# A change to a kernel

A Trainium2 kernel in raw Bass. Each change is traced through the code before it is run; then its result is given, and at the end why.

## The inputs

The reference program's inputs, by name, type and shape:

~~~text
L0_attn_x: float32 [2, 512, 512]
L0_attn_in_proj_w: float32 [18560, 512]
L0_attn_conv_w: float32 [10240, 1, 4]
L0_attn_conv_b: float32 [10240]
L0_attn_dt_bias: float32 [128]
L0_attn_A_log: float32 [128]
L0_attn_D: float32 [128]
L0_attn_norm_w: float32 [8192]
L0_attn_out_proj_w: float32 [512, 8192]
L0_ffn_W: float32 [512, 512]
L0_ffn_b: float32 [512]
L0_ffn_A: float32 [16, 16, 512]
L0_ffn_B: float32 [16, 512, 16]
L0_ffn_probs: float32 [16]
~~~

## The kernel

This version passes the check below. Parts that the changes do not touch are left out, as marked.

~~~python
from contextlib import ExitStack
import numpy as np
import concourse.bass as bass
from concourse import mybir
F32 = mybir.dt.float32
F32R = mybir.dt.float32r
ALU = mybir.AluOpType
ACT = mybir.ActivationFunctionType
BATCH, SEQ, HID = 2, 512, 512
HEADS, HEAD_DIM, STATE, GROUPS, TAPS = 128, 64, 128, 8, 4
INTER = HEADS * HEAD_DIM
P = 128
CHUNKS = SEQ // P
KT = HID // P
UNITS = INTER // GROUPS // P
PAIR = P // HEAD_DIM
GH = HEADS // GROUPS
TILES = 2 + 2 * UNITS
B_TILE, C_TILE = 4, 5
X_TILE = [2 * q if q < 2 else 2 * q + 2 for q in range(UNITS)]
CONVS = 2 + UNITS
CONV_OF = {t: m for m, t in enumerate(sorted([B_TILE, C_TILE] + X_TILE))}
STEPS = BATCH * GROUPS
NORM_EPS = 1e-5
DT_MAX = 100.0
MASKED = -1e30
RAW, SPLIT, OUT_RAW = 6, 3, 4
def reached(eng, semaphore, value):
# ... lines 29 to 74 stand in the diff
        sb = lambda name, shape, dt=F32: ctx.enter_context(nc.sbuf_tensor(name, shape, dt))
        sem = lambda name: ctx.enter_context(nc.semaphore(name))
        xt = sb("xt", [P, TB, HID])
        xn = sb("xn", [P, 2, HID])
# ... lines 79 to 85 stand in the diff
        big = lambda name: sb(name, [P, TB, P])
        z, small, one_plus, logged, dt, sum_a, sum_b, grown, decay = (
            big(n) for n in ("z", "small", "one_plus", "logged", "dt", "sum_a", "sum_b", "grown", "decay"))
        chunk_decay = sb("chunk_decay", [P, BATCH, CHUNKS])
# ... lines 90 to 96 stand in the diff
        dve, act = sem("dve"), sem("act")
        std_ready, xn_ready, turned, high_ready, low_ready = (
            sem(n) for n in ("std_ready", "xn_ready", "turned", "high_ready", "low_ready"))
        wdt_ready, dt_product, abs_ready, exp_ready, one_ready, log_ready = (
            sem(n) for n in ("wdt_ready", "dt_product", "abs_ready", "exp_ready", "one_ready", "log_ready"))
        a_ready, sums_ready, grown_ready, dt_ready = (
            sem(n) for n in ("a_ready", "sums_ready", "grown_ready", "dt_ready"))
        table_turned, table_ready, lora_ready, lora_product = (
            sem(n) for n in ("table_turned", "table_ready", "lora_ready", "lora_product"))
        stats_ready = sem("stats_ready")
        block = ctx.enter_context(nc.Block())
        @block.sync
        def _(sp):
            for b in range(BATCH):
                tb = slice(b * CHUNKS, (b + 1) * CHUNKS)
                sp.dma_start(xt[:, tb], x_tokens[:, tb]).then_inc(x_in[b], 16)
            sp.dma_start(dtb[:], dt_bias).then_inc(small_in, 16)
            sp.dma_start(alog[:], a_log).then_inc(small_in, 16)
            sp.dma_start(wdt[:].rearrange("p k f -> p (k f)"), w_dt).then_inc(small_in, 16)
            sp.dma_start(la[:], lora_a.rearrange("(k p) d -> p k d", p=P)).then_inc(dense_in, 16)
            sp.dma_start(lb[:], lora_b.rearrange("(k p) d -> p k d", p=P)).then_inc(dense_in, 16)
# ... lines 118 to 127 stand in the diff
              .then_inc(stored, 16)
            sp.wait_ge(grown_ready, 1)
            sp.dma_start(by_head(grown_dram), grown[:].rearrange("p (b c) l -> p b (c l)", b=BATCH))\
              .then_inc(stored, 16)
            sp.wait_ge(grown_ready, 2)
            sp.dma_start(chunk_dram.rearrange("(b g) (h c) -> (g h) b c", b=BATCH, c=CHUNKS), chunk_decay[:])\
              .then_inc(stored, 16)
            for kind in range(3):
                sp.wait_ge(table_ready, 2 * (kind + 1))
                for b in range(BATCH):
                    halves = table_dram[b * 2 * GROUPS:(b + 1) * 2 * GROUPS]
# ... lines 139 to 145 stand in the diff
            pool.memset(ident[:], 0.0).then_inc(ident_ready, 1)
            pool.memset(mean_col[:], 1.0 / (INTER // GROUPS)).then_inc(ident_ready, 1)
            pool.memset(eps_col[:], NORM_EPS).then_inc(ident_ready, 1)
            pool.wait_ge(ident_ready, 1)
            pool.affine_select(out=ident[:], in_=ident[:], compare_op=ALU.not_equal, fill=1.0, base=0,
                               pattern=[[-1, P]], channel_multiplier=1).then_inc(ident_ready, 1)
        @block.tensor
        def _(pe):
            pe.wait_ge(ident_ready, 4)
            for tb in range(TB):
                pe.wait_ge(xn_ready, tb + 1)
                if tb >= 4:
                    pe.wait_ge(low_ready, tb - 3)
                for k in range(KT):
# ... lines 160 to 166 stand in the diff
                    pe.matmul(bank[4 + b][:], wdt_high[:, k], low[:, k], start=False, stop=False)
                    mm = pe.matmul(bank[4 + b][:], wdt_low[:, k], high[:, k], start=False, stop=(k == KT - 1))
                mm.then_inc(dt_product, 1)
            pe.wait_ge(lora_ready, ER)
            for k in range(KT):
                for r in range(ER):
                    mm = pe.matmul(bank[k][:], la[:, r, k * P:(k + 1) * P], lb[:, r], start=(r == 0), stop=(r == ER - 1))
                mm.then_inc(lora_product, 1)
            pe.wait_ge(abs_ready, 1)
            for kind, (src, ready, count) in enumerate(((dt, dt_ready, 1), (sum_b, sums_ready, 1),
                                                       (decay, grown_ready, 3))):
                pe.wait_ge(ready, count)
                for b in range(BATCH):
                    to = bank[(4 + 2 * kind + b) % 8]
                    if kind == 2:
                        pe.wait_ge(lora_ready, ER + KT)
                    for c in range(CHUNKS):
                        mm = pe.transpose(to[:, c * P:(c + 1) * P], src[:, b * CHUNKS + c], ident[:])
                    mm.then_inc(table_turned, 1)
        @block.scalar
        def _(s):
            s.wait_ge(small_in, 48)
            s.activation(wdt_high[:], wdt[:], ACT.Copy).then_inc(wdt_ready, 1)
            s.wait_ge(ident_ready, 4)
            for b in range(BATCH):
                s.wait_ge(stats_ready, b + 1)
# ... lines 193 to 199 stand in the diff
            s.activation(a_neg[:], alog[:], ACT.Exp).then_inc(a_ready, 1)
            s.wait_ge(one_ready, 1)
            s.activation(small[:], z[:], ACT.Abs).then_inc(abs_ready, 1)
            s.wait_ge(abs_ready, 1)
            s.activation(small[:], small[:], ACT.Exp, scale=-1.0).then_inc(exp_ready, 1)
            s.wait_ge(one_ready, 2)
            s.activation(logged[:], one_plus[:], ACT.Ln).then_inc(log_ready, 1)
            s.wait_ge(sums_ready, 1)
            s.activation(grown[:], sum_b[:], ACT.Exp).then_inc(grown_ready, 1)
            s.wait_ge(grown_ready, 1)
            s.activation(chunk_decay[:].rearrange("p b c -> p (b c)"), grown[:, :, P - 1], ACT.Copy)\
             .then_inc(grown_ready, 1)
            for i in range(TB):
                last = s.activation(decay[:, i], sum_b[:, i], ACT.Exp, bias=sum_b[:, i, P - 1:P], scale=-1.0)
            last.then_inc(grown_ready, 1)
        @block.vector
        def _(v):
            done = [0]
            def link(op):
                done[0] += 1
                op.then_inc(dve, 1)
                v.wait_ge(dve, done[0])
            for b in range(BATCH):
                v.wait_ge(x_in[b], 16)
                for tb in range(b * CHUNKS, (b + 1) * CHUNKS):
                    link(v.bn_stats(stats[:, tb], xt[:, tb]))
                    last = v.bn_aggr(moments[:, tb], stats[:, tb])
                    if tb % CHUNKS < CHUNKS - 1:
                        link(last)
                last.then_inc(stats_ready, 1)
            v.wait_ge(stats_ready, 2)
            v.wait_ge(std_ready, 2)
            link(v.reciprocal(rstd[:], std[:]))
            v.wait_ge(small_in, 48)
# ... lines 234 to 240 stand in the diff
                                high[:, :, at].bitcast(F32), ALU.subtract).then_inc(low_ready, 1)
            for tb in range(TB):
                if tb >= 2:
                    v.wait_ge(turned, tb - 1)
                v.tensor_scalar(xn[:, tb % 2], xt[:, tb], moments[:, tb, 0:1], rstd[:, tb:tb + 1],
                                ALU.subtract, ALU.mult).then_inc(xn_ready, 1)
# ... lines 247 to 282 left out
            for k in range(KT):
                v.wait_ge(lora_product, k + 1)
                v.tensor_tensor(dense[:, k], bank[k][:], wd[:, k], ALU.add).then_inc(lora_ready, 1)
            for i in range(3 * BATCH):
                kind, b = i // BATCH, i % BATCH
# ... lines 288 to 295 stand in the diff
    state_bank = bank[6]
    carry_bank = bank[7]
    out_banks = (diag_bank[0], diag_bank[1], carry_bank, state_bank)
    LATER = CHUNKS - 1
    H_SLOTS = 4
    with ExitStack() as ctx:
        sb = lambda name, shape, dt=F32: ctx.enter_context(nc.sbuf_tensor(name, shape, dt))
        sem = lambda name: ctx.enter_context(nc.semaphore(name))
        raw = sb("raw", [P, RAW, KT, P])
        w_high, w_low = sb("w_high", [P, SPLIT, KT, P], F32R), sb("w_low", [P, SPLIT, KT, P], F32R)
# ... lines 306 to 308 left out
        sums = sb("sums", [P, 2, PAIR, CHUNKS, P])
        scores = sb("scores", [P, 2, PAIR, CHUNKS, P])
        grown = sb("grown_rows", [P, 2, LATER, P])
        gate = sb("gate", [P, H_SLOTS, SEQ])
        hs = sb("hs", [P, H_SLOTS, SEQ])
# ... lines 314 to 318 left out
        bc_conv = sb("bc_conv", [P, 2, SEQ])
# ... lines 320 to 326 left out
        raw_in = [sem(f"raw_in{i}") for i in range(RAW)]
        out_raw_in = [sem(f"out_raw_in{i}") for i in range(OUT_RAW)]
        sums_in = [sem(f"sums_in{i}") for i in range(2)]
# ... lines 330 to 336 stand in the diff
         diag_done, states_added, state_link, state_ready, carried, skip_added, carry_scaled, y_sum, y_ready,
         y_high_ready, y_low_ready, squared, out_high_ready, out_low_ready) = (
            sem(n) for n in ("gate_ready", "hs_ready", "turned", "xdt_ready", "xdecay_ready", "diff_ready",
                             "masked", "exp_ready", "scores_ready", "diag_done", "states_added", "state_link",
                             "state_ready", "carried", "skip_added", "carry_scaled", "y_sum", "y_ready",
                             "y_high_ready", "y_low_ready", "squared", "out_high_ready", "out_low_ready"))
        square_added = sem("square_added")
        bc_silu, b_turned, b_tok_ready, bc_product, bc_ready, var_done, std_ready, rstd_ready = (
# ... lines 345 to 350 stand in the diff
            if u is None:
                return []
            x = X_TILE[u[2]]
            return [(u[0], u[1], t) for t in ([B_TILE, C_TILE] if bc and u[2] == 2 else []) + [x, x + 1]]
# ... lines 355 to 358 left out
        HALF = UNITS // 2
# ... lines 360 to 363 left out
        def _(sp):
# ... lines 365 to 380 left out
            def body(this, nxt):
                for j in range(UNITS):
# ... lines 383 to 397 left out
                    if u := unit(this, nxt, j + 1):
                        step, g, q = u
                        reached(sp, y_sum, step * UNITS + q - 1)
                        rows = grown_dram[step * UNITS + q].rearrange("(r n) -> r n", r=PAIR)
                        for r in range(PAIR):
                            sp.dma_start(grown[r * HEAD_DIM:(r + 1) * HEAD_DIM, q % 2].rearrange("p c l -> p (c l)"),
                                         rows[r, P:].partition_broadcast(HEAD_DIM)).then_inc(grown_in[q % 2], 16)
                    if u := unit(this, nxt, j + 3):
                        step, g, q = u
                        reached(sp, out_low_ready, step * UNITS + q + 1 - OUT_RAW)
# ... lines 408 to 436 stand in the diff
                reached(pe, w_low_ready, n + 1)
                last, before = (step, t - 3) if t >= 3 else (step - 1, t - 3 + TILES)
                if before in CONV_OF:
# ... lines 440 to 457 stand in the diff
                        pe.wait_ge(xdecay_ready, u + 1)
                        reached(pe, state_ready, u)
                        if j == 0:
                            pe.wait_ge(b_tok_ready, step + 1)
                            reached(pe, mixed_ready, CHUNKS * step)
                        for c in range(LATER):
                            mm = pe.matmul(state_bank[:, c * P:(c + 1) * P], b_tok[:, c],
                                           xdecay[:, s, c].rearrange("p r d -> p (r d)"), start=True, stop=True)
                        mm.then_inc(states_added, 1)
# ... lines 467 to 469 left out
                        for c in range(CHUNKS):
                            for r in range(PAIR):
                                mm = pe.matmul(diag_bank[s][r * HEAD_DIM:(r + 1) * HEAD_DIM, c * P:(c + 1) * P],
# ... lines 473 to 479 stand in the diff
                        reached(pe, xdt_ready, u)
                        if ahead[2] == 1:
                            pe.wait_ge(bc_ready, ahead[0] + 1)
                        for c in range(CHUNKS):
                            mm = pe.transpose(turn_bank[:, c * P:(c + 1) * P], hs[:, s, c * P:(c + 1) * P], ident[:])
                        mm.then_inc(turned, 1)
                    if now:
# ... lines 487 to 490 left out
                        for c in range(LATER):
                            mm = pe.matmul(carry_bank[:, c * P:(c + 1) * P], state[:, c].rearrange("p r d -> p (r d)"),
                                           c_feat[:, (c + 1) * P:(c + 2) * P], start=True, stop=True)
                        mm.then_inc(carried, 1)
                def out_product(c):
                    step = this[0]
                    for q in range(UNITS):
# ... lines 498 to 500 left out
                        at = slice(c * P, (c + 1) * P)
                        pe.matmul(out_banks[c][:], y_high[:, q, at], out_high[:, q], start=(q == 0), stop=False)
                        pe.matmul(out_banks[c][:], y_high[:, q, at], out_low[:, q], start=False, stop=False)
                        mm = pe.matmul(out_banks[c][:], y_low[:, q, at], out_high[:, q], start=False,
# ... lines 505 to 512 stand in the diff
                    pe.wait_ge(square_added, (this[0] + 1) * (UNITS - 1))
                    for c in range(CHUNKS):
                        mm = pe.matmul(state_bank[:, 2 * c:2 * c + 2], square_sum[:, c * P:(c + 1) * P], mean_col[:],
                                       start=True, stop=True)
                    mm.then_inc(var_done, 1)
                if nxt is not None:
                    pe.wait_ge(bc_silu, 2 * nxt[0] + 2)
                    pe.wait_ge(xdt_ready, nxt[0] * UNITS + 1)
                    for c in range(LATER):
                        mm = pe.transpose(turn_bank[:, c * P:(c + 1) * P], b_feat[:, c * P:(c + 1) * P], ident[:])
# ... lines 523 to 526 left out
                if nxt is not None:
                    pe.wait_ge(b_tok_ready, nxt[0] + 1)
                    for c in range(CHUNKS):
                        at = slice(c * P, (c + 1) * P)
                        mm = pe.matmul(turn_bank[:, at], b_feat[:, at], c_feat[:, at], start=True, stop=True)
                    mm.then_inc(bc_product, 1)
                if this is not None:
                    pe.wait_ge(carry_scaled, (this[0] + 1) * UNITS)
                    out_product(2)
# ... lines 536 to 541 stand in the diff
                s.wait_ge(projected, step * TILES + t + 1)
                s.activation(dst, in_bank[t % 3][:], ACT.Identity, scale=tap[:, TAPS - 1:TAPS],
                             bias=tap[:, TAPS:TAPS + 1]).then_inc(tap0_ready, 1)
            def high_part(step, t):
                n = step * TILES + t
                s.wait_ge(raw_in[t % RAW], 16 * (step * (TILES // RAW) + t // RAW + 1))
                reached(s, projected, n + 1 - SPLIT)
                s.activation(w_high[:, t % SPLIT], raw[:, t % RAW], ACT.Copy).then_inc(w_high_ready, 1)
            def finish(step, q):
                u = step * UNITS + q
                s.wait_ge(y_ready, u + 1)
                reached(s, out_done, CHUNKS * step)
                s.activation(y_high[:, q], y[:, q % 2], ACT.Copy, scale=norm_col[:, q:q + 1]).then_inc(y_high_ready, 1)
                if q == 0:
                    reached(s, var_done, step)
                    s.activation(square_sum[:], y[:, 0], ACT.Square).then_inc(squared, 1)
                else:
                    reached(s, square_added, step * (UNITS - 1) + q - 1)
                    s.activation(squares[:], y[:, q % 2], ACT.Square).then_inc(squared, 1)
            def body(this, nxt):
# ... lines 562 to 610 left out
                if this is not None:
                    s.wait_ge(var_done, this[0] + 1)
                    s.activation(g_std[:], state_bank[:, 0:2 * CHUNKS:2], ACT.Sqrt, bias=eps_col[:])\
                     .then_inc(std_ready, 1)
                if nxt is not None:
# ... lines 616 to 621 stand in the diff
                n = step * CONVS + CONV_OF[t]
                if i == 1:
# ... lines 624 to 626 left out
                v.scalar_tensor_tensor(out=dst[:, i:], in0=in_bank[t % 3][:, 0:SEQ - i],
# ... lines 628 to 648 left out
            def carried_state(c, step, q):
# ... lines 650 to 657 left out
                for r in range(PAIR):
                    at = c * P + r * HEAD_DIM
                    op = v.scalar_tensor_tensor(
# ... lines 661 to 666 stand in the diff
                    if ahead:
                        step, g, q = ahead
# ... lines 669 to 671 left out
                        reached(v, diag_done, step * UNITS + q - 1)
# ... lines 673 to 721 left out
                if nxt is not None:
                    for i in range(1, TAPS):
                        tap(i, nxt[0], C_TILE, bc_conv[:, 1], tap_bc[:, 1])
                if this is not None:
                    v.wait_ge(std_ready, this[0] + 1)
                    reached(v, mixed_ready, this[0] * CHUNKS)
                    v.reciprocal(g_rstd[:], g_std[:]).then_inc(rstd_ready, 1)
                    v.wait_ge(rstd_ready, this[0] + 1)
# ... lines 730 to 743 stand in the diff
                n = step * TILES + t
                pool.wait_ge(w_high_ready, n + 1)
                pool.tensor_tensor(w_low[:, t % SPLIT], raw[:, t % RAW], w_high[:, t % SPLIT].bitcast(F32),
                                   ALU.subtract).then_inc(w_low_ready, 1)
# ... lines 748 to 756 left out
            def body(this, nxt):
                for j in range(UNITS):
                    now, ahead = unit(this, nxt, j), unit(this, nxt, j + 1)
                    splits = splits_of(this, nxt, j)
                    if ahead:
                        pool.wait_ge(diff_ready, ahead[0] * UNITS + ahead[2] + 1)
                    for step, g, t in splits[:1]:
                        low_part(step, t)
                    if ahead:
                        at = scores[:, ahead[2] % 2].rearrange("p r c l -> p (r c) l")
                        pool.affine_select(out=at, in_=at, compare_op=ALU.is_ge, fill=MASKED, base=0,
                                           pattern=[[0, PAIR * CHUNKS], [1, P]], channel_multiplier=-1)\
                            .then_inc(masked, 1)
                    if now and j > 0:
                        gated(now[0], j - 1)
                    for step, g, t in splits[1:]:
                        low_part(step, t)
                    if now:
                        pool.wait_ge(out_high_ready, now[0] * UNITS + j + 1)
                        pool.tensor_tensor(out_low[:, j], out_raw[:, j % OUT_RAW], out_high[:, j].bitcast(F32),
                                           ALU.subtract).then_inc(out_low_ready, 1)
                    if now and j > 1:
                        add_squares(now[0], j - 1)
                    if ahead:
                        step, g, q = ahead
                        pool.wait_ge(xdt_ready, step * UNITS + q + 1)
                        reached(pool, states_added, step * UNITS + q - 1)
                        col = table_of(DECAY, q)[:, :, 0:LATER].rearrange("p r c -> p c r")
                        pool.tensor_tensor(xdecay[:, q % 2], xdt[:, q % 2, 0:LATER],
                                           col.unsqueeze(3).to_broadcast([P, LATER, PAIR, HEAD_DIM]), ALU.mult)\
                            .then_inc(xdecay_ready, 1)
                if this is not None:
                    gated(this[0], UNITS - 1)
                if nxt is not None:
                    step, g, t = last_split(nxt)
                    low_part(step, t)
# ... lines 793 to 886 stand in the diff
    a = {k.removeprefix("L0_"): np.asarray(v) for k, v in inputs.items()}
    c = np.ascontiguousarray
    def tiles(w):
        return w.reshape(-1, P, KT, P).transpose(0, 3, 2, 1).reshape(-1, P, KT * P)
    w = tiles(a["attn_in_proj_w"])
    gates, xs, rest = w[:GROUPS * UNITS], w[GROUPS * UNITS:2 * GROUPS * UNITS], w[2 * GROUPS * UNITS:]
    units = np.stack([xs, gates], 1).reshape(GROUPS, 2 * UNITS, P, KT * P)
    w_in = np.concatenate([units[:, :B_TILE], rest[:GROUPS, None], rest[GROUPS:2 * GROUPS, None], units[:, B_TILE:]], 1)
# ... lines 895 to 898 left out
    unit_cols = cols.reshape(2 * GROUPS, UNITS // 2, P, -1).transpose(0, 2, 1, 3).reshape(2 * GROUPS, P, -1)
    conv_bc = np.stack([taps[nx:nx + GROUPS], taps[nx + GROUPS:]], 2).reshape(GROUPS, P, -1)
# ... lines 901 to 917 left out
~~~

## The check

Each version is built for the chip and then run in the instruction-level simulator with its race detector on. The run must end, and the outputs must be finite and agree with the reference within bounds. A version can fail by a data race, a semaphore race, a deadlock, NaN or inf, wrong values, a read of memory that it has not written, or a refusal by the build. The simulator fills memory that was never written with NaN and refuses most reads of bytes that still belong to an earlier tile.

## Change 1, to the kernel above

~~~diff
--- before.py
+++ after.py
@@ -29,46 +29,42 @@
     if not isinstance(value, int) or value > 0:
         eng.wait_ge(semaphore, value)
 def over_groups(eng, body):
-    body(None, (0, 0))
-    body((0, 0), (1, 1))
+    body(None, (0, 0, 0))
+    body((0, 0, 0), (1, 1, 0))
     with eng.Fori(1, GROUPS - 1) as i:
-        body((i, i), (i + 1, i + 1))
-    body((GROUPS - 1, GROUPS - 1), (GROUPS, 0))
+        body((i, i, 0), (i + 1, i + 1, 0))
+    body((GROUPS - 1, GROUPS - 1, 0), (GROUPS, 0, 1))
     with eng.Fori(GROUPS, STEPS - 1) as i:
-        body((i, i - GROUPS), (i + 1, i - (GROUPS - 1)))
-    body((STEPS - 1, GROUPS - 1), None)
+        body((i, i - GROUPS, 1), (i + 1, i - (GROUPS - 1), 1))
+    body((STEPS - 1, GROUPS - 1, 1), None)
 def unit(this, nxt, j):
     at = this if j < UNITS else nxt
     return None if at is None else (at[0], at[1], j % UNITS)
 def build(nc, x, w_in, w_dt, conv_bc, unit_cols, dt_bias, a_log, w_out, w_dense, lora_a, lora_b, probs,
           bias, out):
     scratch = lambda name, shape: nc.dram_tensor(name, shape, F32, kind="Internal").ap()
-    x_high_dram, x_low_dram = scratch("x_high_dram", [P, KT * SEQ]), scratch("x_low_dram", [P, KT * SEQ])
     sums_dram = scratch("sums_dram", [STEPS * UNITS, PAIR * SEQ])
     grown_dram = scratch("grown_dram", [STEPS * UNITS, PAIR * SEQ])
     table_dram = scratch("table_dram", [2 * STEPS, P, 3 * GH // 2 * CHUNKS])
     chunk_dram = scratch("chunk_dram", [STEPS, GH * CHUNKS])
-    mixed_dram = scratch("mixed_dram", [BATCH, P, CHUNKS * HID])
+    mixed_dram = scratch("mixed_dram", [P, CHUNKS * HID])
+    dense_dram = scratch("dense_dram", [P, KT * HID])
     x_tokens = x.rearrange("b (c p) d -> p (b c) d", p=P)
     out_tokens = out.rearrange("b (c p) d -> p (b c) d", p=P)
     with ExitStack() as ctx:
         sb = lambda name, shape, dt=F32: ctx.enter_context(nc.sbuf_tensor(name, shape, dt))
         bank = [ctx.enter_context(nc.psum_tensor(f"bank{i}", [P, 512], F32)) for i in range(8)]
-        x_high, x_low = sb("x_high", [P, KT, SEQ], F32R), sb("x_low", [P, KT, SEQ], F32R)
+        x_high, x_low = sb("x_high", [P, BATCH, KT, SEQ], F32R), sb("x_low", [P, BATCH, KT, SEQ], F32R)
         mixed = sb("mixed", [P, CHUNKS, HID])
-        dense = sb("dense", [P, KT, HID])
         ident = sb("ident", [P, P])
         mean_col = sb("mean_col", [P, 2])
         eps_col = sb("eps_col", [P, 1])
-        prologue(nc, bank, x_high, x_low, mixed, dense, ident, mean_col, eps_col, x_tokens, w_dt, dt_bias, a_log,
-                 w_dense, lora_a, lora_b, probs, x_high_dram, x_low_dram, sums_dram, grown_dram, table_dram,
-                 chunk_dram)
-        mixer(nc, bank, x_high, x_low, mixed, ident, mean_col, eps_col, x_tokens, w_in, conv_bc, unit_cols,
-              w_out, x_high_dram, x_low_dram, sums_dram, grown_dram, table_dram, chunk_dram, mixed_dram)
-        adapter(nc, bank, mixed, dense, ident, eps_col, bias, mixed_dram, out_tokens)
-def prologue(nc, bank, x_high, x_low, mixed, dense, ident, mean_col, eps_col, x_tokens, w_dt, dt_bias, a_log,
-             w_dense, lora_a, lora_b, probs, x_high_dram, x_low_dram, sums_dram, grown_dram, table_dram,
-             chunk_dram):
+        prologue(nc, bank, x_high, x_low, mixed, ident, mean_col, eps_col, x_tokens, w_dt, dt_bias, a_log, w_dense,
+                 lora_a, lora_b, probs, dense_dram, sums_dram, grown_dram, table_dram, chunk_dram)
+        mixer(nc, bank, x_high, x_low, mixed, ident, mean_col, eps_col, x_tokens, w_in, conv_bc, unit_cols, w_out,
+              bias, dense_dram, sums_dram, grown_dram, table_dram, chunk_dram, mixed_dram, out_tokens)
+def prologue(nc, bank, x_high, x_low, mixed, ident, mean_col, eps_col, x_tokens, w_dt, dt_bias, a_log, w_dense,
+             lora_a, lora_b, probs, dense_dram, sums_dram, grown_dram, table_dram, chunk_dram):
     TB = BATCH * CHUNKS
     ER = lora_a.shape[0] // P
     with ExitStack() as ctx:
@@ -79,7 +75,6 @@
         stats = sb("stats", [P, TB, 6])
         moments = sb("moments", [P, TB, 2])
         std, rstd = sb("std", [P, TB]), sb("rstd", [P, TB])
-        next_high, next_low = sb("next_high", [P, KT, SEQ], F32R), sb("next_low", [P, KT, SEQ], F32R)
         wdt = sb("wdt", [P, KT, P])
         wdt_high, wdt_low = sb("wdt_high", [P, KT, P], F32R), sb("wdt_low", [P, KT, P], F32R)
         dtb, alog, a_neg = sb("dtb", [P, 1]), sb("alog", [P, 1]), sb("a_neg", [P, 1])
@@ -90,7 +85,7 @@
         table = sb("table", [P, 3, BATCH, HEADS, CHUNKS])
         la, lb = sb("la", [P, ER, HID]), sb("lb", [P, ER, HID])
         pr = sb("pr", [P, ER])
-        wd = sb("wd", [P, KT, HID])
+        wd, dense = sb("wd", [P, KT, HID]), sb("dense", [P, KT, HID])
         x_in = [sem(f"x_in{b}") for b in range(BATCH)]
         small_in, dense_in, mixed_in, stored = sem("small_in"), sem("dense_in"), sem("mixed_in"), sem("stored")
         ident_ready = sem("ident_ready")
@@ -118,10 +113,6 @@
             sp.dma_start(pr[:], probs).then_inc(dense_in, 16)
             sp.dma_start(wd[:], w_dense.rearrange("(k p) d -> p k d", p=P)).then_inc(dense_in, 16)
             sp.dma_start(mixed[:], x_tokens[:, 0:CHUNKS]).then_inc(mixed_in, 16)
-            sp.wait_ge(high_ready, TB)
-            sp.dma_start(x_high_dram, next_high[:].rearrange("p k s -> p (k s)").bitcast(F32)).then_inc(stored, 16)
-            sp.wait_ge(low_ready, TB)
-            sp.dma_start(x_low_dram, next_low[:].rearrange("p k s -> p (k s)").bitcast(F32)).then_inc(stored, 16)
             sp.wait_ge(sums_ready, 1)
             by_head = lambda t: t.rearrange("(b q) (r n) -> (q r) b n", b=BATCH, r=PAIR)
             sp.dma_start(by_head(sums_dram), sum_b[:].rearrange("p (b c) l -> p b (c l)", b=BATCH))\
@@ -139,7 +130,9 @@
                     sp.dma_start(halves.rearrange("g p (k n) -> k p g n", k=3)[kind],
                                  table[:, kind, b].rearrange("p (g h) c -> p g (h c)", g=2 * GROUPS))\
                       .then_inc(stored, 16)
-            sp.wait_ge(stored, 16 * (5 + 3 * BATCH))
+            sp.wait_ge(lora_ready, ER + KT)
+            sp.dma_start(dense_dram, dense[:].rearrange("p k d -> p (k d)")).then_inc(stored, 16)
+            sp.wait_ge(stored, 16 * (4 + 3 * BATCH))
             sp.wait_ge(mixed_in, 16)
         @block.gpsimd
         def _(pool):
@@ -160,7 +153,7 @@
                     mm = pe.transpose(bank[tb % 4][:, k * P:(k + 1) * P], xn[:, tb % 2, k * P:(k + 1) * P], ident[:])
                 mm.then_inc(turned, 1)
             pe.wait_ge(wdt_ready, 2)
-            for b, (high, low) in enumerate(((x_high, x_low), (next_high, next_low))):
+            for b, (high, low) in enumerate((x_high[:, b], x_low[:, b]) for b in range(BATCH)):
                 pe.wait_ge(low_ready, CHUNKS * (b + 1))
                 for k in range(KT):
                     pe.matmul(bank[4 + b][:], wdt_high[:, k], high[:, k], start=(k == 0), stop=False)
@@ -193,7 +186,7 @@
                 tb = slice(b * CHUNKS, (b + 1) * CHUNKS)
                 s.activation(std[:, tb], moments[:, tb, 1], ACT.Sqrt, bias=eps_col[:]).then_inc(std_ready, 1)
             for tb in range(TB):
-                high = x_high if tb < CHUNKS else next_high
+                high = x_high[:, tb // CHUNKS]
                 s.wait_ge(turned, tb + 1)
                 s.activation(high[:, :, tb % CHUNKS * P:(tb % CHUNKS + 1) * P],
                              bank[tb % 4][:].rearrange("p (k t) -> p k t", k=KT), ACT.Copy).then_inc(high_ready, 1)
@@ -234,7 +227,7 @@
             v.wait_ge(wdt_ready, 1)
             v.tensor_tensor(wdt_low[:], wdt[:], wdt_high[:].bitcast(F32), ALU.subtract).then_inc(wdt_ready, 1)
             def split_low(tb):
-                low, high = (x_low, x_high) if tb < CHUNKS else (next_low, next_high)
+                low, high = x_low[:, tb // CHUNKS], x_high[:, tb // CHUNKS]
                 at = slice(tb % CHUNKS * P, (tb % CHUNKS + 1) * P)
                 v.wait_ge(high_ready, tb + 1)
                 v.tensor_tensor(low[:, :, at], bank[tb % 4][:].rearrange("p (k t) -> p k t", k=KT),
@@ -288,8 +281,8 @@
                 v.wait_ge(table_turned, i + 1)
                 v.tensor_copy(table[:, kind, b].rearrange("p h c -> p c h"),
                               bank[(4 + i) % 8][:].rearrange("p (c h) -> p c h", c=CHUNKS)).then_inc(table_ready, 1)
-def mixer(nc, bank, x_high, x_low, mixed, ident, mean_col, eps_col, x_tokens, w_in, conv_bc, unit_cols,
-          w_out, x_high_dram, x_low_dram, sums_dram, grown_dram, table_dram, chunk_dram, mixed_dram):
+def mixer(nc, bank, x_high, x_low, mixed, ident, mean_col, eps_col, x_tokens, w_in, conv_bc, unit_cols, w_out,
+          bias, dense_dram, sums_dram, grown_dram, table_dram, chunk_dram, mixed_dram, out_tokens):
     in_bank = bank[0:3]
     turn_bank = bank[3]
     diag_bank = bank[4:6]
@@ -330,7 +323,7 @@
         grown_in = [sem(f"grown_in{i}") for i in range(2)]
         tables_in, chunk_in, cols_in = ([sem(f"{n}{i}") for i in range(2)] for n in ("tables_in", "chunk_in", "cols_in"))
         tap_bc_in = sem("tap_bc_in")
-        x_reload, mixed_store, mixed_load = sem("x_reload"), sem("mixed_store"), sem("mixed_load")
+        mixed_store, mixed_load = sem("mixed_store"), sem("mixed_load")
         w_high_ready, w_low_ready, projected = sem("w_high_ready"), sem("w_low_ready"), sem("projected")
         tap0_ready, tap_chain, conv_ready = sem("tap0_ready"), sem("tap_chain"), sem("conv_ready")
         (gate_ready, hs_ready, turned, xdt_ready, xdecay_ready, diff_ready, masked, exp_ready, scores_ready,
@@ -345,6 +338,18 @@
             sem(n) for n in ("bc_silu", "b_turned", "b_tok_ready", "bc_product", "bc_ready", "var_done",
                              "std_ready", "rstd_ready"))
         out_done, mixed_ready = sem("out_done"), sem("mixed_ready")
+        TB = BATCH * CHUNKS
+        first_mixed = scores[:].rearrange("p q r c l -> p (q r) (c l)")
+        dense = sums[:].rearrange("p q r c l -> p (q r) (c l)")
+        xa = [first_mixed[:, c] for c in range(CHUNKS)] + [mixed[:, c] for c in range(CHUNKS)]
+        xn, xt = hs[:, 0:2], hs[:, 2:4]
+        bias_row = bc_conv[:, 0]
+        stats, moments = sb("stats2", [P, TB, 6]), sb("moments2", [P, TB, 2])
+        std, rstd = sb("std2", [P, TB]), sb("rstd2", [P, TB])
+        dense_in, bias_in, mean_ready, ln_std_ready, ln_rstd_ready, xn_ready, xt_turned, xt_ready, product, biased, ready, stored = (
+            sem(n) for n in ("dense_in", "bias_in", "mean_ready", "ln_std_ready", "ln_rstd_ready", "xn_ready2",
+                             "xt_turned", "xt_ready", "product", "biased", "result_ready", "stored2"))
+        stats_link = sem("stats_link")
         block = ctx.enter_context(nc.Block())
         def tiles_of(this, nxt, j, bc=True):
             u = unit(this, nxt, j)
@@ -408,29 +413,31 @@
                         sp.dma_start(out_raw[:, q % OUT_RAW], w_out[g * UNITS + q]).then_inc(out_raw_in[q % OUT_RAW], 16)
                     if nxt is None:
                         continue
-                    step, g = nxt
+                    step, g, _ = nxt
                     if j == 3:
                         reached(sp, conv_ready, (step - 1) * CONVS + CONV_OF[C_TILE] + 1)
                         sp.dma_start(tap_bc[:].rearrange("p t k -> p (t k)"), conv_bc[g]).then_inc(tap_bc_in, 16)
-                    if j == 5:
-                        if isinstance(step, int) and step == GROUPS:
-                            sp.wait_ge(projected, step * TILES)
-                            sp.dma_start(x_high[:].bitcast(F32).rearrange("p k s -> p (k s)"), x_high_dram)\
-                              .then_inc(x_reload, 16)
-                            sp.dma_start(x_low[:].bitcast(F32).rearrange("p k s -> p (k s)"), x_low_dram)\
-                              .then_inc(x_reload, 16)
-                if this is not None and isinstance(this[0], int) and (this[0] + 1) % GROUPS == 0:
-                    b = this[0] // GROUPS
-                    sp.wait_ge(mixed_ready, CHUNKS * (this[0] + 1))
-                    sp.dma_start(mixed_dram[b], mixed[:].rearrange("p c d -> p (c d)")).then_inc(mixed_store, 16)
-                    sp.wait_ge(mixed_store, 16 * (b + 1))
-                    if b + 1 < BATCH:
-                        sp.dma_start(mixed[:], x_tokens[:, (b + 1) * CHUNKS:(b + 2) * CHUNKS])\
-                          .then_inc(mixed_load, 16)
+                if nxt is not None and isinstance(nxt[0], int) and nxt[0] == GROUPS:
+                    sp.wait_ge(mixed_ready, CHUNKS * GROUPS)
+                    sp.dma_start(mixed_dram, mixed[:].rearrange("p c d -> p (c d)")).then_inc(mixed_store, 16)
+                    sp.wait_ge(mixed_store, 16)
+                    sp.dma_start(mixed[:], x_tokens[:, CHUNKS:]).then_inc(mixed_load, 16)
+                if nxt is None:
+                    sp.wait_ge(bc_silu, 2 * STEPS)
+                    sp.dma_start(bias_row, bias.partition_broadcast(P)).then_inc(bias_in, 16)
+                    sp.wait_ge(diff_ready, STEPS * UNITS)
+                    sp.dma_start(dense.rearrange("p k d -> p (k d)"), dense_dram).then_inc(dense_in, 16)
+                    sp.wait_ge(diag_done, STEPS * UNITS)
+                    sp.dma_start(first_mixed.rearrange("p c d -> p (c d)"), mixed_dram).then_inc(mixed_load, 16)
             over_groups(sp, body)
+            for tb in range(TB):
+                sp.wait_ge(ready, tb + 1)
+                sp.dma_start(out_tokens[:, tb], xa[tb]).then_inc(stored, 16)
+            sp.wait_ge(stored, 16 * TB)
         @block.tensor
         def _(pe):
-            def project(step, t):
+            def project(at, t):
+                step, _, b = at
                 n, slot = step * TILES + t, t % SPLIT
                 to = in_bank[t % 3]
                 reached(pe, w_high_ready, n + 1)
@@ -440,18 +447,16 @@
                     reached(pe, conv_ready, last * CONVS + CONV_OF[before] + 1)
                 else:
                     reached(pe, gate_ready, last * UNITS + X_TILE.index(before - 1) + 1)
-                if isinstance(step, int) and step == GROUPS and t == 0:
-                    pe.wait_ge(x_reload, 32)
                 for k in range(KT):
-                    pe.matmul(to[:], w_high[:, slot, k], x_high[:, k], start=(k == 0), stop=False)
-                    pe.matmul(to[:], w_high[:, slot, k], x_low[:, k], start=False, stop=False)
-                    mm = pe.matmul(to[:], w_low[:, slot, k], x_high[:, k], start=False, stop=(k == KT - 1))
+                    pe.matmul(to[:], w_high[:, slot, k], x_high[:, b, k], start=(k == 0), stop=False)
+                    pe.matmul(to[:], w_high[:, slot, k], x_low[:, b, k], start=False, stop=False)
+                    mm = pe.matmul(to[:], w_low[:, slot, k], x_high[:, b, k], start=False, stop=(k == KT - 1))
                 mm.then_inc(projected, 1)
             def body(this, nxt):
                 for j in range(UNITS):
                     now, ahead, second = (unit(this, nxt, j + i) for i in range(3))
                     if second:
-                        project(second[0], X_TILE[second[2]])
+                        project(this if j + 2 < UNITS else nxt, X_TILE[second[2]])
                     if now:
                         step, g, _ = now
                         u, s = step * UNITS + j, j % 2
@@ -473,7 +478,7 @@
                                                xdt[:, s, c, r], scores[:, s, r, c], start=True, stop=True)
                         mm.then_inc(diag_done, 1)
                     if second:
-                        project(second[0], X_TILE[second[2]] + 1)
+                        project(this if j + 2 < UNITS else nxt, X_TILE[second[2]] + 1)
                     if ahead:
                         u, s = ahead[0] * UNITS + ahead[2], ahead[2] % H_SLOTS
                         pe.wait_ge(hs_ready, u + 1)
@@ -505,8 +510,8 @@
                                        stop=(q == UNITS - 1))
                     mm.then_inc(out_done, 1)
                 if nxt is not None:
-                    project(nxt[0], B_TILE)
-                    project(nxt[0], C_TILE)
+                    project(nxt, B_TILE)
+                    project(nxt, C_TILE)
                 if this is not None:
                     pe.wait_ge(skip_added, (this[0] + 1) * UNITS - 1)
                     out_product(0)
@@ -536,6 +541,26 @@
                     pe.wait_ge(std_ready, this[0] + 1)
                     out_product(3)
             over_groups(pe, body)
+            def product_of(tb):
+                pe.wait_ge(xt_ready, tb + 1)
+                if tb == 0:
+                    pe.wait_ge(dense_in, 16)
+                if tb >= 2:
+                    pe.wait_ge(ready, tb - 1)
+                for k in range(KT):
+                    mm = pe.matmul(bank[2 + tb % 2][:], xt[:, tb % 2, k * P:(k + 1) * P], dense[:, k],
+                                   start=(k == 0), stop=(k == KT - 1))
+                mm.then_inc(product, 1)
+            for tb in range(TB):
+                pe.wait_ge(xn_ready, tb + 1)
+                if tb >= 2:
+                    pe.wait_ge(xt_ready, tb - 1)
+                for k in range(KT):
+                    mm = pe.transpose(bank[tb % 2][:, k * P:(k + 1) * P], xn[:, tb % 2, k * P:(k + 1) * P], ident[:])
+                mm.then_inc(xt_turned, 1)
+                if tb >= 1:
+                    product_of(tb - 1)
+            product_of(TB - 1)
         @block.scalar
         def _(s):
             def tap0(step, t, dst, tap):
@@ -616,6 +641,16 @@
                     s.wait_ge(bc_product, nxt[0] + 1)
                     s.activation(bc[:].rearrange("p c l -> p (c l)"), turn_bank[:], ACT.Copy).then_inc(bc_ready, 1)
             over_groups(s, body)
+            for tb in range(TB):
+                if tb in (0, 2):
+                    b = tb // 2
+                    s.wait_ge(mean_ready, b + 1)
+                    at = slice(b * CHUNKS, (b + 1) * CHUNKS)
+                    s.activation(std[:, at], moments[:, at, 1], ACT.Sqrt, bias=eps_col[:]).then_inc(ln_std_ready, 1)
+                s.wait_ge(xt_turned, tb + 1)
+                if tb >= 2:
+                    s.wait_ge(product, tb - 1)
+                s.activation(xt[:, tb % 2], bank[tb % 2][:], ACT.Copy).then_inc(xt_ready, 1)
         @block.vector
         def _(v):
             def tap(i, step, t, dst, tap):
@@ -661,6 +696,35 @@
                         out=state[:, c, r], in0=state[:, c - 1, r], scalar=chunk_tab[:, PAIR * q + r, c:c + 1],
                         in1=state_bank[:, at:at + HEAD_DIM], op0=ALU.mult, op1=ALU.add)
                 op.then_inc(state_link if c < LATER - 1 else state_ready, 1)
+            def norm_stats(b):
+                if b == 0:
+                    v.wait_ge(mixed_load, 32)
+                else:
+                    v.wait_ge(mixed_ready, STEPS * CHUNKS)
+                at = range(b * CHUNKS, (b + 1) * CHUNKS)
+                for tb in at:
+                    op = v.bn_stats(stats[:, tb], xa[tb])
+                op.then_inc(stats_link, 1)
+                v.wait_ge(stats_link, b + 1)
+                for tb in at:
+                    op = v.bn_aggr(moments[:, tb], stats[:, tb])
+                op.then_inc(mean_ready, 1)
+            def norm_stats_end(b):
+                at = slice(b * CHUNKS, (b + 1) * CHUNKS)
+                v.wait_ge(ln_std_ready, b + 1)
+                v.reciprocal(rstd[:, at], std[:, at]).then_inc(ln_rstd_ready, 1)
+            def normed(tb):
+                b = tb // CHUNKS
+                v.wait_ge(mean_ready, b + 1)
+                v.wait_ge(ln_rstd_ready, b + 1)
+                if tb >= 2:
+                    v.wait_ge(xt_turned, tb - 1)
+                v.tensor_scalar(xn[:, tb % 2], xa[tb], moments[:, tb, 0:1], rstd[:, tb:tb + 1],
+                                ALU.subtract, ALU.mult).then_inc(xn_ready, 1)
+            def finish(tb):
+                v.wait_ge(product, tb + 1)
+                v.wait_ge(biased, tb + 1)
+                v.tensor_tensor(xa[tb], bank[2 + tb % 2][:], xa[tb], ALU.add).then_inc(ready, 1)
             def body(this, nxt):
                 for j in range(UNITS):
                     now, ahead, second = (unit(this, nxt, j + i) for i in range(3))
@@ -730,14 +794,28 @@
                     if isinstance(this[0], int) and this[0] == GROUPS:
                         v.wait_ge(mixed_load, 16)
                     add_out(0)
+                    if nxt is None:
+                        norm_stats(0)
                     add_out(1)
                 if nxt is not None:
                     v.wait_ge(bc_ready, nxt[0] + 1)
                     score(nxt[0], 0)
                 if this is not None:
                     add_out(2)
+                    if nxt is None:
+                        norm_stats_end(0)
+                        normed(0)
+                        normed(1)
                     add_out(3)
             over_groups(v, body)
+            norm_stats(1)
+            for tb in range(2, TB):
+                normed(tb)
+                finish(tb - 2)
+                if tb == 2:
+                    norm_stats_end(1)
+            finish(TB - 2)
+            finish(TB - 1)
         @block.gpsimd
         def _(pool):
             def low_part(step, t):
@@ -793,94 +871,10 @@
                 if this is not None:
                     add_squares(this[0], UNITS - 1)
             over_groups(pool, body)
-def adapter(nc, bank, mixed, dense, ident, eps_col, bias, mixed_dram, out_tokens):
-    TB = BATCH * CHUNKS
-    with ExitStack() as ctx:
-        sb = lambda name, shape, dt=F32: ctx.enter_context(nc.sbuf_tensor(name, shape, dt))
-        sem = lambda name: ctx.enter_context(nc.semaphore(name))
-        xa = sb("xa", [P, TB, HID])
-        xn = sb("xn2", [P, 2, HID])
-        xt = sb("xt2", [P, 2, HID])
-        bias_row = sb("bias_row", [P, HID])
-        stats, moments = sb("stats2", [P, TB, 6]), sb("moments2", [P, TB, 2])
-        std, rstd = sb("std2", [P, TB]), sb("rstd2", [P, TB])
-        loaded = [sem(f"loaded{b}") for b in range(BATCH)]
-        bias_in, stats_ready, std_ready, xn_ready, turned, xt_ready, product, ready, link_sem, stored = (
-            sem(n) for n in ("bias_in", "stats2_ready", "std2_ready", "xn2_ready", "turned2", "xt2_ready",
-                             "product", "result_ready", "link2", "stored2"))
-        block = ctx.enter_context(nc.Block())
-        @block.sync
-        def _(sp):
-            for b in range(BATCH):
-                sp.dma_start(xa[:, b * CHUNKS:(b + 1) * CHUNKS].rearrange("p c d -> p (c d)"), mixed_dram[b])\
-                  .then_inc(loaded[b], 16)
-            sp.dma_start(bias_row[:], bias.partition_broadcast(P)).then_inc(bias_in, 16)
+            pool.wait_ge(bias_in, 16)
             for tb in range(TB):
-                sp.wait_ge(ready, tb + 1)
-                sp.dma_start(out_tokens[:, tb], xa[:, tb]).then_inc(stored, 16)
-            sp.wait_ge(stored, 16 * TB)
-        @block.tensor
-        def _(pe):
-            def product_of(tb):
-                pe.wait_ge(xt_ready, tb + 1)
-                if tb >= 2:
-                    pe.wait_ge(ready, tb - 1)
-                for k in range(KT):
-                    mm = pe.matmul(bank[2 + tb % 2][:], xt[:, tb % 2, k * P:(k + 1) * P], dense[:, k],
-                                   start=(k == 0), stop=(k == KT - 1))
-                mm.then_inc(product, 1)
-            for tb in range(TB):
-                pe.wait_ge(xn_ready, tb + 1)
-                if tb >= 2:
-                    pe.wait_ge(xt_ready, tb - 1)
-                for k in range(KT):
-                    mm = pe.transpose(bank[tb % 2][:, k * P:(k + 1) * P], xn[:, tb % 2, k * P:(k + 1) * P], ident[:])
-                mm.then_inc(turned, 1)
-                if tb >= 1:
-                    product_of(tb - 1)
-            product_of(TB - 1)
-        @block.scalar
-        def _(s):
-            for b in range(BATCH):
-                s.wait_ge(stats_ready, b + 1)
-                tb = slice(b * CHUNKS, (b + 1) * CHUNKS)
-                s.activation(std[:, tb], moments[:, tb, 1], ACT.Sqrt, bias=eps_col[:]).then_inc(std_ready, 1)
-            for tb in range(TB):
-                s.wait_ge(turned, tb + 1)
-                if tb >= 2:
-                    s.wait_ge(product, tb - 1)
-                s.activation(xt[:, tb % 2], bank[tb % 2][:], ACT.Copy).then_inc(xt_ready, 1)
-        @block.vector
-        def _(v):
-            done = [0]
-            def link(op):
-                done[0] += 1
-                op.then_inc(link_sem, 1)
-                v.wait_ge(link_sem, done[0])
-            def finish(tb):
-                v.wait_ge(product, tb + 1)
-                v.tensor_tensor(xa[:, tb], bank[2 + tb % 2][:], xa[:, tb], ALU.add).then_inc(ready, 1)
-            for b in range(BATCH):
-                v.wait_ge(loaded[b], 16)
-                for tb in range(b * CHUNKS, (b + 1) * CHUNKS):
-                    link(v.bn_stats(stats[:, tb], xa[:, tb]))
-                    last = v.bn_aggr(moments[:, tb], stats[:, tb])
-                    if tb % CHUNKS < CHUNKS - 1:
-                        link(last)
-                last.then_inc(stats_ready, 1)
-            v.wait_ge(stats_ready, 2)
-            v.wait_ge(std_ready, 2)
-            link(v.reciprocal(rstd[:], std[:]))
-            v.wait_ge(bias_in, 16)
-            for tb in range(TB):
-                if tb >= 2:
-                    v.wait_ge(turned, tb - 1)
-                v.tensor_scalar(xn[:, tb % 2], xa[:, tb], moments[:, tb, 0:1], rstd[:, tb:tb + 1],
-                                ALU.subtract, ALU.mult).then_inc(xn_ready, 1)
-                link(v.tensor_tensor(xa[:, tb], xa[:, tb], bias_row[:], ALU.add))
-                if tb >= 1:
-                    finish(tb - 1)
-            finish(TB - 1)
+                pool.wait_ge(xn_ready, tb + 1)
+                pool.tensor_tensor(xa[tb], xa[tb], bias_row, ALU.add).then_inc(biased, 1)
 def kernel(**inputs):
     from concourse import bacc
     from concourse.bass_utils import run_bass_kernel_spmd
~~~

### Trace

1. Hunks in order.
- `over_groups` carries a third element, the batch index `b`.
- `build` drops `x_high_dram`/`x_low_dram`, makes `mixed_dram` one batch, adds `dense_dram`, doubles `x_high`/`x_low`, moves `dense` into the prologue and drops `adapter`.
- The prologue writes both batches into `x_high[:, b]` and stores `dense`, with a new `stored` total.
- The mixer gains aliases: `first_mixed` on `scores`, `dense` on `sums`, `xn`/`xt` on `hs`, and `bias_row` on `bc_conv[:, 0]`. It also gains small statistics buffers and about a dozen semaphores.
- SP: the reload is gone; there is one store and one load of `mixed` at group 8, then tail loads and output stores.
- PE: `project` takes a tuple; the tail has transposes in banks 0/1 and products in banks 2/3.
- ScalarE, VectorE and Pool: tail work after or inside the last body.

2. Batch index. In `body((7,7,0),(8,0,1))`, j=0..5 project with `this` (b=0), while j=6,7 and B/C project with `nxt` (b=1). The loop from 8 keeps b=1. With `this` None, `unit` gives None for j+2<8, so `project(None…)` is not reached; with `nxt` None, j=6,7 give no `second`. `step, g, _ = nxt` matches three elements. Other printed uses index `[0]` or `[1]` through `unit`; the helper `last_split` is left out. Both batches' x splits are written in the prologue block, so dropping `x_reload` leaves no unwritten read.

3. Prologue. In the generator `(x_high[:, b], x_low[:, b]) for b in range(BATCH)` the inner `b` has its own scope. `low_ready` and `high_ready` keep their counts of 8. The stores now are sums, grown, chunk, six tables and dense: 10, and the wait is `16 * (4 + 3 * BATCH)` = 160. The dense store follows `sp.wait_ge(lora_ready, ER + KT)`, which VectorE reaches before its table copies, so no cycle forms.

4. Is `mixed` reloaded safely? At nxt[0]=8 SP waits `mixed_ready` ≥ 32, stores, waits `mixed_store` ≥ 16, then loads with `mixed_load`. VectorE's `wait_ge(mixed_load, 16)` needs an int `this[0] == GROUPS`, yet step 8 as `this` occurs only inside `Fori(GROUPS, STEPS - 1)`, where the index is a register, so that wait is not emitted. The load has the same issue point and the same preceding waits in both versions. The path to `add_out(0)` of step 8 still goes through `out_done`, which needs out-weight loads that SP issues later. The Trainium skill's DMA page says such issue order does not order completion. The change neither adds nor removes a wait here: `x_reload`, the only removed one, covered other buffers and was issued before this load. The unemitted wait lowers confidence slightly.

5. Can `mixed_load` ≥ 32 be met wrongly? Exactly two DMAs increment it, 16 each, so 32 requires both to have landed in full. No intermediate value is waited on in emitted code.

6. `first_mixed` over `scores`: 2·2·4·128 = 2048 elements, viewed as [P,4,512]. Last reader: the PE diagonal matmuls, 16·8 = 128 `diag_done`; SP waits `STEPS * UNITS` = 128. The mask, exp and product writers precede those reads. `dense` over `sums`: SP waits `diff_ready` ≥ 128, one increment per unit, as Pool's `ahead[0] * UNITS + ahead[2] + 1` shows. `bias_row`: SP waits `bc_silu` ≥ 32, and 2·15+2 = 32 is the last value. No B/C work follows with `nxt` None.

7. `xn` over `hs` slots 0/1, `xt` over slots 2/3. `normed(0)` comes after `add_out(2)`, behind out products that need the whole of step 15's y. The hs transposes by PE and the skip reads come before those products. ScalarE writes `xt[0]` only after `xt_turned` ≥ 1, hence after `normed(0)`. The body of `add_out` is only partly visible, but its increments are four per step by `CHUNKS * step`.

8. Does VectorE block inside the last body? `norm_stats(0)` waits `mixed_load` 32; SP's conditions (32, 128, 128) are all met before `out_done` of step 15. `norm_stats_end(0)` waits `ln_std_ready` 1; ScalarE leaves its last body after the `var_done` Sqrt and then waits only `mean_ready` 1, already issued. PE needs nothing from `normed` before `out_product(3)`. No cycle.

9. Statistics on one queue. Four `bn_stats` run, the last incrementing `stats_link`, followed by a wait of b+1; then four `bn_aggr` run, the last incrementing `mean_ready`. The Trainium skill's PSUM page calls VectorE's queue strict FIFO, and the increment fires on completion of the last op. `normed` waits `mean_ready` and `ln_rstd_ready` on its own engine, which closes the scalar-operand hazard in the skill's VectorE page.

10. Tail by hand.
- tb=0: PE transposes into bank 0; ScalarE copies `xt[0]`.
- tb=1: bank 1, then `product_of(0)` into bank 2 after `xt_ready` 1 and `dense_in` 16.
- VectorE: `norm_stats(1)` (`mixed_ready` 64 = 16·4), `normed(2)` after `xt_turned` 1, `finish(0)` after product 1 and biased 1, then `norm_stats_end(1)`. ScalarE at tb=2 supplies `ln_std_ready` 2 before waiting for `xt_turned` 3.
- PE tb=3: `product_of(2)` waits `ready` 1, given by `finish(0)`.
- tb=7: `normed(7)`, `finish(5)`; `finish(6)` needs product 7, issued after transpose 7; `finish(7)` needs product 8. SP stores at `ready` 1..8.
Every count resolves.

11. Banks. Banks 0..2 were `in_bank` and bank 3 `turn_bank`; their last readers fed y and the out products, so transpose 0 follows them. Reuse of banks 0/1 waits `xt_ready` tb-1, and of banks 2/3 `ready` tb-1. `out_product(3)` uses bank 6, disjoint. Pool's add touches only SBUF, after `xn_ready` tb+1, and `finish` waits `biased`. PE's read of `xt[tb % 2]` is protected by ScalarE's `product` ≥ tb-1.

12. Space. In the mixer, x splits add 16 KiB, persistent `dense` leaves with 8, and small buffers add about 0.3: net +8.3 KiB per partition. Persistent now: 32+8+0.5 = 40.5 KiB. Printed mixer buffers: raw 12, w 12, sums 8, scores 8, grown 3, gate 8, hs 8, bc_conv 4 = 63. By use, the out weights and y splits need another 72, and xdt, xdecay, state, y, squares, features and bc about 24, giving near 199.5 KiB. The remaining buffers are left out, so the total cannot be formed against about 208 KiB. This is the main open risk.

13. Weighing. No wait count, alias or engine order fails. The riskiest new access is the DMA into `first_mixed` over live `scores`, closed by `sp.wait_ge(diag_done, STEPS * UNITS)`. The forecast is a pass, with a space refusal as the chief alternative and the unemitted `mixed_load` wait next.

Verdict before the run: it passes the check (chance of passing: 74 in 100).

### Result

The version passed the check.

## Why change 1 passed

A near version deadlocked:

~~~text
DeadlockException: Deadlock detected!
simulate(): machine quiescent with 12 timeline(s) still parked — deadlock:
  Core 0: DVE waits for ACT, ACT waits for PE, PE waits for DVE.
  The program has branches, so an instruction said to be still to come may never run.
  Core 0: DVE is stuck at I-8392 (Reciprocal, kernel.py:714): ln_std_ready (Sem195) is 1 and must be >= 2. ACT I-6402 (Activation, kernel.py:647) would add 1, but comes 4 instructions after I-6396, where ACT is stuck.
[cut]
~~~

From that version to this one:

~~~diff
--- before.py
+++ after.py
@@ -642,13 +642,14 @@
                     s.activation(bc[:].rearrange("p c l -> p (c l)"), turn_bank[:], ACT.Copy).then_inc(bc_ready, 1)
             over_groups(s, body)
-            for b in range(BATCH):
-                s.wait_ge(mean_ready, b + 1)
-                tb = slice(b * CHUNKS, (b + 1) * CHUNKS)
-                s.activation(std[:, tb], moments[:, tb, 1], ACT.Sqrt, bias=eps_col[:]).then_inc(ln_std_ready, 1)
-                for tb in range(b * CHUNKS, (b + 1) * CHUNKS):
-                    s.wait_ge(xt_turned, tb + 1)
-                    if tb >= 2:
-                        s.wait_ge(product, tb - 1)
-                    s.activation(xt[:, tb % 2], bank[tb % 2][:], ACT.Copy).then_inc(xt_ready, 1)
+            for tb in range(TB):
+                if tb in (0, 2):
+                    b = tb // 2
+                    s.wait_ge(mean_ready, b + 1)
+                    at = slice(b * CHUNKS, (b + 1) * CHUNKS)
+                    s.activation(std[:, at], moments[:, at, 1], ACT.Sqrt, bias=eps_col[:]).then_inc(ln_std_ready, 1)
+                s.wait_ge(xt_turned, tb + 1)
+                if tb >= 2:
+                    s.wait_ge(product, tb - 1)
+                s.activation(xt[:, tb % 2], bank[tb % 2][:], ACT.Copy).then_inc(xt_ready, 1)
         @block.vector
         def _(v):
@@ -809,10 +810,10 @@
             over_groups(v, body)
             norm_stats(1)
-            norm_stats_end(1)
-            for tb in range(TB):
-                if tb >= 1:
-                    finish(tb - 1)
-                if tb + 1 < TB and tb >= 1:
-                    normed(tb + 1)
+            for tb in range(2, TB):
+                normed(tb)
+                finish(tb - 2)
+                if tb == 2:
+                    norm_stats_end(1)
+            finish(TB - 2)
             finish(TB - 1)
         @block.gpsimd
~~~

The tail could most easily have broken in the order of ScalarE's second `Sqrt` and VectorE's use of it. In the near version's program order ScalarE had the copies of tiles 0 to 3 before the second `Sqrt`, and VectorE had `norm_stats_end(1)` before `normed(2)`.

The message has DVE at `Reciprocal` with `ln_std_ready` 1 of 2, ACT waiting for PE, and PE for DVE. By the code, the PE and ACT waits are `xn_ready` 3 and `xt_turned` 3, since `normed(2)` stood behind the blocked reciprocal.

Here `if tb in (0, 2):` puts the second `Sqrt` before the wait for `xt_turned` 3. It needs only `mean_ready` 2, which `norm_stats(1)` gives without any later tile, and ScalarE reaches it after tile 1, normalised in the last body. `norm_stats_end(1)` now follows `normed(2)` and `finish(0)`; `normed(4)` gets `ln_rstd_ready` 2.

By the code, the ScalarE move alone breaks the cycle (not run). The VectorE move alone would not: tile 3 would still need `normed(3)` behind the reciprocal (not run). The rule, from the code and confirmed by the message: an engine must issue what another waits for before any wait of its own that only work behind that other engine's wait can satisfy.

The trace in hindsight. Step 10 decided it, with "supplies `ln_std_ready` 2 before waiting for `xt_turned` 3", the very order that the near version broke. Step 4 is false in "`x_reload`, the only removed one": `sp.wait_ge(projected, step * TILES)` went too; it guarded the removed reload of `x_high`, so nothing depends on it. For the same reason "the same preceding waits in both versions" and "neither adds nor removes a wait here" are false: in the old SP order that `projected` wait, at `j == 5`, came before the load of `mixed`.

Step 4 also assumes that the `Fori` index is not an int, and the pass does not settle the ordering of that load on a chip. Step 7 rests partly on the left-out body of `add_out`. Step 12 estimates 72 and 24 KiB, from their uses, for buffers whose declarations are not printed; the result settles that the kernel fits. Step 13 names the load into `scores` as riskiest, though the near failure lay in the tail order.

To carry over. When a tail pipeline is split into two batches across engines, trace the second batch's statistics and confirm that each engine issues its share before any wait that only work behind another engine's wait for that share can satisfy.
